# A change to a kernel

A Trainium2 kernel in raw Bass. Each change is traced through the code before it is run; then its result is given, and at the end why.

## The inputs

From the reference program:

~~~python
kernel_name = 'mk_gnn_preln_d4_gnn_r16_1abbb4'
~~~

The reference program's inputs, by name, type and shape:

~~~text
x: float32 [3125, 128]
src: int32 [100000]
dst: int32 [100000]
edge_attr_64: float32 [100000, 64]
edge_weight: float32 [100000]
L0_gnn_W: float32 [3, 128, 128]
L0_gnn_a_src: float32 [3, 128]
L0_gnn_a_dst: float32 [3, 128]
L0_gnn_b: float32 [3, 128]
L1_gnn_mW1: float32 [320, 128]
L1_gnn_mb1: float32 [128]
L1_gnn_mW2: float32 [128, 128]
L1_gnn_mb2: float32 [128]
L1_gnn_mW3: float32 [128, 128]
L1_gnn_mb3: float32 [128]
L1_gnn_uW1: float32 [256, 128]
L1_gnn_ub1: float32 [128]
L1_gnn_uW2: float32 [128, 128]
L1_gnn_ub2: float32 [128]
L1_gnn_gamma: float32 [128]
L1_gnn_beta: float32 [128]
L2_gnn_Wl0: float32 [128, 128]
L2_gnn_bl0: float32 [128]
L2_gnn_Wr0: float32 [128, 128]
L2_gnn_br0: float32 [128]
L2_gnn_att0: float32 [4, 32]
L2_gnn_bias0: float32 [128]
L2_gnn_g0: float32 [128]
L2_gnn_b0: float32 [128]
L2_gnn_Wl1: float32 [128, 128]
L2_gnn_bl1: float32 [128]
L2_gnn_Wr1: float32 [128, 128]
L2_gnn_br1: float32 [128]
L2_gnn_att1: float32 [4, 32]
L2_gnn_bias1: float32 [128]
L2_gnn_g1: float32 [128]
L2_gnn_b1: float32 [128]
L3_gnn_W1: float32 [128, 128]
L3_gnn_b1: float32 [128]
L3_gnn_g1: float32 [128]
L3_gnn_be1: float32 [128]
L3_gnn_W2: float32 [128, 128]
L3_gnn_b2: float32 [128]
L3_gnn_g2: float32 [128]
L3_gnn_be2: float32 [128]
~~~

## The kernel

This version passes the check below. Parts that the changes do not touch are left out, as marked.

~~~python
import concourse.bass as bass
from concourse import mybir
from contextlib import ExitStack, contextmanager
F32 = mybir.dt.float32
I32 = mybir.dt.int32
BF16 = mybir.dt.bfloat16
ALU = mybir.AluOpType
ACT = mybir.ActivationFunctionType
AX = mybir.AxisListType
N = 3125
# ... lines 11 to 34 stand in the diff
def phase(nc, *names):
    sems = [nc.alloc_semaphore(name=f"{n}_{nc.next_id()}") for n in names]
    yield sems
    nc.clear_and_free_semaphores(sems)
    nc.all_engine_barrier()
def buffers(nc, ctx):
    def sb(name, shape, dt=F32):
        return ctx.enter_context(nc.sbuf_tensor(f"{name}_{nc.next_id()}", shape, dt))
    def pb(name, shape, dt=F32):
        return ctx.enter_context(nc.psum_tensor(f"{name}_{nc.next_id()}", shape, dt))
    return sb, pb
def chained(eng, sem):
    count = [0]
    def step(ins):
        count[0] += 1
        ins.then_inc(sem, 1)
        eng.wait_ge(sem, count[0])
        return count[0]
    return step
def wait(eng, sem, value):
    if not isinstance(value, int) or value > 0:
        eng.wait_ge(sem, value)
def group_at(i, r):
    return i + r // RING, r % RING
def pipeline(nc, eng, c, depth, step):
# ... lines 60 to 62 left out
        _, values = nc.values_load_multi_w_load_instructions(
            c.gblk[0:1, bass.ds(g, n)], engines=[eng.engine], min_val=0, max_val=NB - 1,
            skip_runtime_bounds_check_because="the sort counts the blocks that end before a group, NB - 1 at most")
# ... lines 66 to 76 left out
    last = RING * turns + 1
    b = blocks(last, NG - last)
    for s in range(last, NG):
        step(plain(s, b, last))
# ... lines 81 to 270 stand in the diff
                           allow_small_or_imprecise_dtypes=True)
                    g.iota(c.minus_p[:, :], [[0, 1]], base=0, channel_multiplier=-1,
                           allow_small_or_imprecise_dtypes=True)
                    g.memset(c.ones[:, :], 1.0).then_inc(consts, 1)
                    g.memset(c.ident[:, :], 0.0).then_inc(consts, 1)
                    g.wait_ge(consts, 2)
                    g.affine_select(out=c.ident[:, :], in_=c.ident[:, :], compare_op=ALU.not_equal, fill=1.0,
                                    base=0, pattern=[[-1, P]], channel_multiplier=1).then_inc(consts, 1)
                    g.wait_ge(consts, 3)
                    g.tensor_copy(c.identb[:, :], c.ident[:, :])
def normalise(nc, c, x, out, relu=True, scale=None, shift=None, add_to=None, elu=False):
    with ExitStack() as ctx:
        sb, pb = buffers(nc, ctx)
# ... lines 284 to 290 left out
        rows = sb("ln_rows", [BN, 2, D])
# ... lines 292 to 298 left out
                def _(sp):
                    if not plain:
                        sp.dma_start(rows[:, 0, :], scale.partition_broadcast(BN)).then_inc(rows_in, 16)
                        sp.dma_start(rows[:, 1, :], shift.partition_broadcast(BN)).then_inc(rows_in, 16)
# ... lines 303 to 349 left out
        sb, pb = buffers(nc, ctx)
# ... lines 351 to 398 left out
                def _(sp):
                    if table is not None:
                        sp.wait_ge(added, NB)
                        sp.dma_start(table.rearrange("(b p) f -> p b f", p=BN), out[:, :, 0:table_cols]) \
                            .then_inc(stored, 16)
                        sp.wait_ge(stored, 16)
# ... lines 405 to 429 left out
        ins = pe.matmul(ps[0:BN, q * P:(q + 1) * P], c.dlob[:, bass.ds(g, 1), q].to_broadcast([P, BN]), c.identb[:, :],
                        start=True, stop=True)
    return ins
def one_hot(ve, c, out, g, weight=None):
# ... lines 434 to 438 left out
        ins = ve.tensor_scalar(out[:, k, :], c.iota[:, :], c.dlo[:, bass.ds(g, 1), k], weight(k), ALU.is_equal, ALU.mult)
    return ins
GA = 131
GW = 136
PART = 2 * GA
PARTS = 3
def gat_pass(nc, c, table):
    with ExitStack() as ctx:
        sb, pb = buffers(nc, ctx)
        rows = [sb(f"rows{r}", [P, TG, GW]) for r in range(RING)]
        idxb = [sb(f"idxb{r}", [P, TG], I32) for r in range(RING)]
        dist = sb("dist", [BN, GE])
        hott = [sb(f"hott{r}", [BN, GE], BF16) for r in range(RING)]
        pen = [sb(f"pen{k}", [BN, GE]) for k in range(2)]
        hotp = [sb(f"hotp{k}", [P, TG, BN]) for k in range(2)]
        parts = sb("parts", [P, TG, PARTS], BF16)
        srow = sb("srow", [TG * PARTS, P], BF16)
        sel = sb("sel", [TG * PARTS, TG, BN], BF16)
        junk = sb("junk", [BN, GE])
# ... lines 458 to 659 left out
        sb, pb = buffers(nc, ctx)
# ... lines 661 to 668 left out
                def _(sp):
                    sp.dma_start(wx[:, 0:D], w).then_inc(w_in, 16)
                    with nc.allow_non_contiguous_dma("one column"):
                        sp.dma_start(a2[:, 0:1], a_src.rearrange("(f a) -> f a", a=1)).then_inc(w_in, 16)
                        sp.dma_start(a2[:, 1:2], a_dst.rearrange("(f a) -> f a", a=1)).then_inc(w_in, 16)
                @block.tensor
                def _(pe):
                    pe.wait_ge(w_in, 48)
                    pe.transpose(pw[:, :], wx[:, 0:D], c.ident[:, :]).then_inc(w_turned, 1)
                    pe.wait_ge(w_out, 1)
                    pe.matmul(pa[:, :], wt[:, :], a2[:, :], start=True, stop=True).then_inc(wa, 1)
# ... lines 680 to 690 left out
        parts = c.rows[:, :, :].bitcast(BF16)
# ... lines 692 to 705 left out
                def _(sp):
                    sp.wait_ge(split, 1)
                    sp.dma_start(table.rearrange("(b p) f -> p b f", p=BN), c.rows[:, :, :]).then_inc(stored, 16)
                    sp.wait_ge(stored, 16)
def gat_norm(nc, c, bias, out, add_to=None):
    with ExitStack() as ctx:
        sb, pb = buffers(nc, ctx)
# ... lines 713 to 719 left out
        ps = [pb(f"ps_bn{k}", [BN, D]) for k in range(2)]
        with phase(nc, "v", "b_in", "z_ready", "mean_ready", "centred", "squared", "var_ready", "std_ready") as \
                (v, b_in, z_ready, mean_ready, centred, squared, var_ready, std_ready):
            with nc.Block() as block:
                @block.sync
                def _(sp):
                    sp.dma_start(bias_r[:, 0, :], bias.partition_broadcast(BN)).then_inc(b_in, 16)
                @block.vector
                def _(ve):
# ... lines 729 to 734 left out
                    ve.tensor_tensor(z[:, :, :], z[:, :, :], bias_r[:, :, :].to_broadcast(full), ALU.add).then_inc(z_ready, 1)
                    ve.wait_ge(mean_ready, 1)
                    step(ve.tensor_scalar(mean[:, 0, :], ps[0][:, :], 1.0 / N, None, ALU.mult))
                    ve.tensor_tensor(z[:, :, :], z[:, :, :], mean[:, :, :].to_broadcast(full), ALU.subtract).then_inc(centred, 1)
# ... lines 739 to 746 left out
                def _(act):
                    act.wait_ge(centred, 1)
                    act.activation(sq[:, :, :], z[:, :, :], ACT.Square).then_inc(squared, 1)
                    act.wait_ge(var_ready, 1)
                    act.activation(std[:, 0, :], ps[1][:, :], ACT.Sqrt, bias=eps[:, 0:1], scale=1.0 / N).then_inc(std_ready, 1)
                @block.tensor
                def _(pe):
# ... lines 754 to 760 stand in the diff
        with nc.Block() as block:
            @block.sync
            def _(sp):
                for dst, src in pairs:
                    sp.dma_start(dst, src).then_inc(loaded, 16)
                sp.wait_ge(loaded, 16 * len(pairs))
MA = D + 2
def mlp_pass(nc, c, table, recs, w1, b1, w2, b2):
    with ExitStack() as ctx:
        sb, pb = buffers(nc, ctx)
        rows = [sb(f"rows{r}", [P, TG, D]) for r in range(RING)]
        feat = [sb(f"feat{r}", [P, TG, EF]) for r in range(RING)]
        idxb = [sb(f"idxb{r}", [P, TG], I32) for r in range(RING)]
        hot = [sb(f"hot{r}", [P, TG, BN]) for r in range(RING)]
        dist = sb("dist", [BN, GE])
        hott = [sb(f"hott{k}", [BN, GE], BF16) for k in range(2)]
# ... lines 777 to 783 left out
        b2r = sb("b2r", [P, 1, D])
        ps_tgt = pb("ps_tgt", [P, 512])
        ps_featt = pb("ps_featt", [P, 512])
# ... lines 787 to 793 stand in the diff
                (idx_ready, in0, in1, in2, in3, in4, in5, in6, in7, feat0, feat1, feat2, feat3, feat4, feat5, feat6, feat7, w_in, ones_set,
                 hot_ready, tgt_ready, dist_ready, hott_ready, featt_ready, featt_out,
                 sum1, gelu1, sum2, biased, wcol, gelu2, agg_done, acc_done, begun):
            rows_in, feat_in = (in0, in1, in2, in3, in4, in5, in6, in7), (feat0, feat1, feat2, feat3, feat4, feat5, feat6, feat7)
            with nc.Block() as block:
                @block.gpsimd
                def _(g):
                    gather_rows(g, table, rows, idxb, idx_ready, rows_in, agg_done, begun)
                @block.sync
                def _(sp):
                    sp.dma_start(w1c[:, :], w1[2 * D:2 * D + EF, :]).then_inc(w_in, 16)
                    sp.dma_start(w2s[:, :], w2).then_inc(w_in, 16)
                    with nc.allow_non_contiguous_dma("one column"):
                        sp.dma_start(b1c[:, :], b1.rearrange("(f a) -> f a", a=1)).then_inc(w_in, 16)
                    sp.dma_start(b2r[:, 0, :], b2.partition_broadcast(P)).then_inc(w_in, 16)
                    def load(i, r):
                        wait(sp, featt_ready, RING * i + r - RING + 1)
                        sp.dma_start(feat[r][:, :, :], rv[:, bass.ds(RING * i + r, 1), :, 0:EF] if not isinstance(i, int)
                                     else rv[:, RING * i + r, :, 0:EF]).then_inc(feat_in[r], 16)
# ... lines 813 to 820 left out
                def _(pe):
                    pe.wait_ge(w_in, 64)
                    pe.wait_ge(ones_set, 2)
                    def step(stages):
                        last, mid, first = stages
# ... lines 826 to 931 left out
def gatv2_pass(nc, c, table, att):
    with ExitStack() as ctx:
        sb, pb = buffers(nc, ctx)
        SC = TG * HEADS
        CUT = SC + HEADS
        rows = [sb(f"rows{r}", [P, TG, D]) for r in range(RING)]
        idxb = [sb(f"idxb{r}", [P, TG], I32) for r in range(RING)]
        hot = [sb(f"hot{r}", [P, TG, BN]) for r in range(RING)]
        hott = [sb(f"hott{r}", [BN, GE], BF16) for r in range(RING)]
# ... lines 941 to 945 left out
        parts = [sb(f"parts{k}", [P, P], BF16) for k in range(2)]
# ... lines 947 to 949 left out
        junk = [sb(f"junk{k}", [BN, GE]) for k in range(2)]
# ... lines 951 to 990 left out
                def _(sp):
                    with nc.allow_non_contiguous_dma("one column"):
                        sp.dma_start(attc[:, :], att.rearrange("h (f a) -> (h f) a", a=1)).then_inc(w_in, 16)
# ... lines 994 to 1221 left out
def gcn_pass(nc, c, table):
    with ExitStack() as ctx:
        sb, pb = buffers(nc, ctx)
        rows = [sb(f"rows{r}", [P, TG, D]) for r in range(RING)]
        idxb = [sb(f"idxb{r}", [P, TG], I32) for r in range(RING)]
        hot = [sb(f"hot{k}", [P, TG, BN]) for k in range(2)]
        ps_acc = [pb(f"ps_acc{k}", [BN, 512]) for k in range(2)]
        with phase(nc, "idx_ready", "in0", "in1", "in2", "in3", "in4", "in5", "in6", "in7", "hot_ready", "agg_done", "acc_done", "begun") as \
                (idx_ready, in0, in1, in2, in3, in4, in5, in6, in7, hot_ready, agg_done, acc_done, begun):
            rows_in = (in0, in1, in2, in3, in4, in5, in6, in7)
            with nc.Block() as block:
                @block.gpsimd
                def _(g):
                    gather_rows(g, table, rows, idxb, idx_ready, rows_in, agg_done, begun)
                @block.scalar
                def _(act):
                    first_idx(act, c, idxb, idx_ready)
                    def step(stages):
                        if stages[0]:
                            next_idx(act, c, idxb, idx_ready, rows_in, *stages[0][0:2])
                    pipeline(nc, act, None, 2, step)
                @block.vector
                def _(ve):
                    def step(stages):
                        last, first = stages
# ... lines 1247 to 1251 left out
                        if last:
# ... lines 1253 to 1256 left out
                            ve.tensor_tensor(c.acc[:, bass.ds(b, 1), 0:D], c.acc[:, bass.ds(b, 1), 0:D],
                                             ps_acc[k][:, 0:D].unsqueeze(1), ALU.add).then_inc(acc_done, 1)
                    pipeline(nc, ve, c, 2, step)
                @block.tensor
                def _(pe):
                    def step(stages):
                        if stages[0]:
                            i, r, _ = stages[0]
                            g, k = RING * i + r, r % 2
                            pe.wait_ge(rows_in[r], (i + 1) * (16 * TG))
                            pe.wait_ge(hot_ready, g + 1)
# ... lines 1268 to 1279 left out
def vector_steps(nc, build):
    with phase(nc, "v") as (v,):
        with nc.Block() as block:
            @block.vector
            def _(ve):
                build(ve, chained(ve, v))
def gnn_kernel(nc, a, out):
# ... lines 1287 to 1295 stand in the diff
        c.x = sb("x", full)
        c.h = sb("h", full)
        c.idx = sb("idx", [P, NG + RING, TG], I32)
        c.dlo = sb("dlo", [P, NG, TG])
        c.dlob = sb("dlob", [P, NG, TG], BF16)
        c.wgt = sb("wgt", [P, NG, TG])
        c.gblk = sb("gblk", [1, NG], I32)
        c.iota = sb("iota", [P, BN])
        c.ident = sb("ident", [P, P])
        c.identb = sb("identb", [P, P], BF16)
        c.minus_p = sb("minus_p", [P, 1])
        c.ones = sb("ones_pp", [P, P])
        c.acc = sb("acc", [BN, NB, GW])
# ... lines 1309 to 1317 stand in the diff
            for l in range(3):
                gat_tables(nc, c, c.h, a["L0_gnn_W"][l], a["L0_gnn_a_src"][l], a["L0_gnn_a_dst"][l], gat_tab)
                gat_pass(nc, c, gat_tab)
                gat_norm(nc, c, a["L0_gnn_b"][l], c.h, add_to=c.x if l == 2 else None)
        normalise(nc, c, c.x, c.h)
        with ExitStack() as layer:
# ... lines 1324 to 1329 left out
            add = lb("add", full)
            cnt = lb("cnt", [BN, 2, NB])
# ... lines 1332 to 1338 left out
            def before(ve, step):
# ... lines 1340 to 1395 left out
        with ExitStack() as layer:
# ... lines 1397 to 1407 left out
                    def _(ve):
                        step = chained(ve, v)
                        step(ve.tensor_scalar(has[:, :], c.deg[:, :], 0.0, None, ALU.is_gt))
                        ve.tensor_scalar(dinv[:, :], c.deg[:, :], 1e-12, None, ALU.max).then_inc(deg_ready, 1)
                        ve.wait_ge(root_ready, 1)
                        step(ve.reciprocal(dinv[:, :], dinv[:, :]))
                        step(ve.tensor_tensor(dinv[:, :], dinv[:, :], has[:, :], ALU.mult))
                    @block.scalar
                    def _(act):
                        act.wait_ge(deg_ready, 1)
                        act.activation(dinv[:, :], dinv[:, :], ACT.Sqrt).then_inc(root_ready, 1)
            for l in range(2):
# ... lines 1420 to 1426 left out
                vector_steps(nc, after)
                n = str(l + 1)
                normalise(nc, c, c.other, c.h, scale=a["L3_gnn_g" + n], shift=a["L3_gnn_be" + n],
                          add_to=c.x if l == 1 else None)
        with phase(nc, "stored") as (stored,):
# ... lines 1432 to 1439 stand in the diff
    from concourse import mybir as _mybir
    from concourse.bass_utils import run_bass_kernel_spmd as _run
    nc = _bacc.Bacc("TRN2", target_bir_lowering=False, num_devices=1)
# ... lines 1443 to 1451 left out
~~~

## The check

Each version is built for the chip and then run in the instruction-level simulator with its race detector on. The run must end, and the outputs must be finite and agree with the reference within bounds. A version can fail by a data race, a semaphore race, a deadlock, NaN or inf, wrong values, a read of memory that it has not written, or a refusal by the build. The simulator fills memory that was never written with NaN and refuses most reads of bytes that still belong to an earlier tile.

## Change 1, to the kernel above

~~~diff
--- before.py
+++ after.py
@@ -11,24 +11,29 @@
 E = 100000
 D = 128
 P = 128
-BN = 125
-NB = N // BN
+BN = 128
+NB = (N + BN - 1) // BN
+NODES = NB * BN
+REST = N - (NB - 1) * BN
+CELLS = NB
 TG = 4
 GE = TG * P
 NG = (E + NB * (GE - 1)) // GE
 SLOTS = NG * GE
-EP = 125
-EC = E // EP
+ET = 784
+LT = E - (P - 1) * ET
+HT = 16
+SEG = 7
 EF = 64
 META = 4
 REC = EF + META
 SC_T = 8
-LD_G = 11
 RING = 8
 HEADS = 4
 HD = D // HEADS
 EPS = 1e-5
 BIG = float(2 ** 100)
+OUTSIDE = -1048576.0
 class Chip:
     pass
 @contextmanager
@@ -81,190 +86,336 @@
 def sort_edges(nc, c, src, dst, w, ea, recs):
     with ExitStack() as ctx:
         sb, pb = buffers(nc, ctx)
-        FR = SLOTS // P // 8
+        vals = sb("vals", [P, ET, 2], BF16)
+        meta = sb("meta", [P, ET, META])
+        iota32 = sb("iota32", [P, 32], BF16)
+        before = sb("before", [CELLS, ET + 1, NB])
+        base = sb("base", [CELLS, NB])
+        gend = sb("gend", [CELLS, NB])
+        count_cells(nc, c, src, dst, w, recs, vals, meta, iota32, before, base, gend)
+        scatter_records(nc, c, ea, recs, vals, meta, iota32, before, base, gend)
+def edge_pieces(load, flat, tile):
+    head = flat[0:(P - 1) * ET].rearrange("(p t) -> p t", p=P - 1)
+    load(tile[0:112, :], head[0:112, :])
+    load(tile[112:P - 1, :], head[112:P - 1, :])
+    load(tile[P - 1:P, 0:LT], flat[(P - 1) * ET:E].rearrange("(p t) -> p t", p=1))
+def count_cells(nc, c, src, dst, w, recs, vals, meta, iota32, before, base, gend):
+    with ExitStack() as ctx:
+        sb, pb = buffers(nc, ctx)
+        FR = SLOTS // P // 16
         blank = sb("blank", [P, FR, REC])
-        dst_i = sb("dst_i", [EP, EC], I32)
-        src_i = sb("src_i", [EP, EC], I32)
-        w_f = sb("w_f", [EP, EC])
-        dst_f = sb("dst_f", [EP, EC])
-        blk = sb("blk", [EP, EC])
-        off = sb("off_by", [EP, EC])
-        oh = sb("oh", [EP, EC])
-        ones = sb("ones", [EP, EC])
-        scan = sb("scan", [EP, EC])
-        rank = sb("rank", [EP, EC])
-        tmp_i = sb("tmp_i", [EP, EC], I32)
-        pos = sb("pos", [EP, EC], I32)
-        meta = sb("meta", [EP, EC, META])
-        bid = sb("bid", [EP, NB])
-        upper = sb("upper", [EP, EP])
-        tot = sb("tot", [EP, NB])
-        cnt = sb("cnt", [EP, NB])
-        fl = sb("fl", [EP, NB])
-        fl_i = sb("fl_i", [EP, NB], I32)
-        gt = sb("gt", [EP, NB])
-        gend = sb("gend", [EP, NB])
-        base = sb("base", [EP, NB])
+        dst_i = sb("dst_i", [P, ET], I32)
+        src_i = sb("src_i", [P, ET], I32)
+        w_f = sb("w_f", [P, ET])
+        blk_i = sb("blk_i", [P, ET], I32)
+        low_i = sb("low_i", [P, ET], I32)
+        blk_f = sb("blk_f", [P, ET])
+        ones = sb("ones", [CELLS, SEG * HT])
+        upper = sb("upper", [CELLS, CELLS])
+        hot = [sb(f"hot{k}", [P, HT, 2, 32], BF16) for k in range(2)]
+        cnt = sb("cnt", [CELLS, NB])
+        cnt_i = sb("cnt_i", [CELLS, NB], I32)
+        fl = sb("fl", [CELLS, NB])
+        ps_h = [pb(f"ps_h{k}", [CELLS, 512]) for k in range(2)]
+        ps_b = pb("ps_b", [CELLS, 2, NB])
+        with phase(nc, "edges_in", "src_in", "w_in", "blanked", "blank_set", "consts", "cleared", "v", "vals_ready",
+                   "hot_ready", "counted", "counts_out", "tot_ready", "cnt_ready") as \
+                (edges_in, src_in, w_in, blanked, blank_set, consts, cleared, v, vals_ready,
+                 hot_ready, counted, counts_out, tot_ready, cnt_ready):
+            with nc.Block() as block:
+                @block.sync
+                def _(sp):
+                    sp.wait_ge(cleared, 3)
+                    edge_pieces(lambda to, of: sp.dma_start(to, of).then_inc(edges_in, 16), dst, dst_i)
+                    edge_pieces(lambda to, of: sp.dma_start(to, of).then_inc(src_in, 16), src, src_i)
+                    edge_pieces(lambda to, of: sp.dma_start(to, of).then_inc(w_in, 16), w, w_f)
+                    sp.wait_ge(blank_set, 4)
+                    for k in range(16):
+                        rows = P * FR
+                        sp.dma_start(recs[k * rows:(k + 1) * rows, :].rearrange("(p a) f -> p a f", p=P),
+                                     blank[:, :, :]).then_inc(blanked, 16)
+                    sp.wait_ge(blanked, 16 * 16)
+                @block.gpsimd
+                def _(g):
+                    g.iota(iota32[:, :], [[1, 32]], base=0, channel_multiplier=0,
+                           allow_small_or_imprecise_dtypes=True).then_inc(consts, 1)
+                    g.memset(ones[:, :], 1.0).then_inc(consts, 1)
+                    g.memset(upper[:, :], 1.0).then_inc(consts, 1)
+                    g.wait_ge(consts, 3)
+                    g.affine_select(out=upper[:, :], in_=upper[:, :], compare_op=ALU.is_gt, fill=0.0,
+                                    base=0, pattern=[[1, CELLS]], channel_multiplier=-1).then_inc(consts, 1)
+                    g.memset(blank[:, :, :], 0.0).then_inc(blank_set, 1)
+                    g.wait_ge(blank_set, 1)
+                    g.memset(blank[:, :, EF + 1:EF + 2], -1.0).then_inc(blank_set, 1)
+                    g.memset(blank[:, :, EF + 3:EF + 4], OUTSIDE).then_inc(blank_set, 1)
+                    g.memset(before[:, 0:1, :], 0.0).then_inc(blank_set, 1)
+                @block.vector
+                def _(ve):
+                    step = chained(ve, v)
+                    ve.memset(dst_i[:, :], 1 << 20).then_inc(cleared, 1)
+                    ve.memset(src_i[:, :], 1 << 20).then_inc(cleared, 1)
+                    ve.memset(w_f[:, :], 0.0).then_inc(cleared, 1)
+                    ve.wait_ge(edges_in, 48)
+                    step(ve.tensor_scalar(blk_i[:, :], dst_i[:, :], 7, None, ALU.arith_shift_right))
+                    ve.tensor_copy(vals[:, :, 1], blk_i[:, :])
+                    step(ve.tensor_copy(blk_f[:, :], blk_i[:, :]))
+                    ve.wait_ge(src_in, 48)
+                    step(ve.tensor_scalar(low_i[:, :], src_i[:, :], 7, None, ALU.arith_shift_right))
+                    step(ve.tensor_copy(vals[:, :, 0], low_i[:, :]))
+                    ve.wait_ge(consts, 4)
+                    ve.wait_ge(blank_set, 4)
+                    def seen(q):
+                        ve.wait_ge(counts_out, SEG * (q + 1))
+                        for b in range(NB):
+                            if q:
+                                start = before[:, q * SEG * HT, b:b + 1]
+                                ve.wait_ge(v, before_seg)
+                            span = before[:, q * SEG * HT + 1:(q + 1) * SEG * HT + 1, b]
+                            ins = ve.tensor_tensor_scan(span, ones[:, :], span, start if q else 0.0, ALU.mult, ALU.add)
+                        return step(ins)
+                    before_seg = 0
+                    for n in range(ET // HT):
+                        wait(ve, counted, n - 1)
+                        ve.tensor_tensor(hot[n % 2][:, :, :, :].rearrange("p t a j -> p (t a) j"),
+                                         iota32[:, :].unsqueeze(1).to_broadcast([P, 2 * HT, 32]),
+                                         vals[:, n * HT:(n + 1) * HT, :].rearrange("p t a -> p (t a)").unsqueeze(2)
+                                         .to_broadcast([P, 2 * HT, 32]), ALU.is_equal).then_inc(hot_ready, 1)
+                        if n % SEG == SEG - 1 and n > SEG:
+                            before_seg = seen(n // SEG - 1)
+                    before_seg = seen(ET // HT // SEG - 1)
+                    ve.tensor_copy(cnt[:, :], before[:, ET, :]).then_inc(tot_ready, 1)
+                    ve.wait_ge(w_in, 48)
+                    ve.tensor_copy(meta[:, :, 2], w_f[:, :])
+                    ve.wait_ge(cnt_ready, 1)
+                    step(ve.tensor_scalar(cnt_i[:, :], ps_b[:, 1, :], float(GE - 1), None, ALU.add))
+                    step(ve.tensor_scalar(cnt_i[:, :], cnt_i[:, :], 9, None, ALU.arith_shift_right))
+                    step(ve.tensor_copy(fl[:, :], cnt_i[:, :]))
+                    step(ve.tensor_tensor_scan(gend[:, :], ones[:, 0:NB], fl[:, :], 0.0, ALU.mult, ALU.add))
+                    step(ve.tensor_tensor(base[:, :], gend[:, :], fl[:, :], ALU.subtract))
+                    step(ve.scalar_tensor_tensor(base[:, :], base[:, :], float(GE), ps_b[:, 0, :], ALU.mult, ALU.add))
+                    step(ve.tensor_copy(c.base[:, :], base[:, :]))
+                    step(ve.tensor_copy(c.tot[:, :], cnt[:, :]))
+                    step(ve.tensor_copy(meta[:, :, 0], src_i[:, :]))
+                    step(ve.scalar_tensor_tensor(meta[:, :, 3], blk_f[:, :], float(NODES), meta[:, :, 0], ALU.mult, ALU.add))
+                    step(ve.tensor_scalar(low_i[:, :], dst_i[:, :], P - 1, None, ALU.bitwise_and))
+                    step(ve.tensor_copy(meta[:, :, 1], low_i[:, :]))
+                @block.tensor
+                def _(pe):
+                    for n in range(ET // HT):
+                        pe.wait_ge(hot_ready, n + 1)
+                        wait(pe, counts_out, n - 1)
+                        for t in range(HT):
+                            ins = pe.matmul(ps_h[n % 2][:, t * NB:(t + 1) * NB], hot[n % 2][:, t, 0, 0:CELLS],
+                                            hot[n % 2][:, t, 1, 0:NB], start=True, stop=True)
+                        ins.then_inc(counted, 1)
+                    pe.wait_ge(consts, 4)
+                    pe.wait_ge(tot_ready, 1)
+                    pe.matmul(ps_b[:, 0, :], upper[:, :], cnt[:, :], start=True, stop=True)
+                    pe.matmul(ps_b[:, 1, :], ones[:, 0:CELLS], cnt[:, :], start=True, stop=True).then_inc(cnt_ready, 1)
+                @block.scalar
+                def _(act):
+                    for n in range(ET // HT):
+                        act.wait_ge(counted, n + 1)
+                        act.activation(before[:, 1 + n * HT:1 + (n + 1) * HT, :].rearrange("p t b -> p (t b)"),
+                                       ps_h[n % 2][:, 0:HT * NB], ACT.Copy).then_inc(counts_out, 1)
+def scatter_records(nc, c, ea, recs, vals, meta, iota32, before, base, gend):
+    BATCHES = ET // SC_T
+    with ExitStack() as ctx:
+        sb, pb = buffers(nc, ctx)
+        hot = [sb(f"hot{k}", [P, SC_T, 2, 32], BF16) for k in range(2)]
+        hott = [sb(f"hott{k}", [64, SC_T * P]) for k in range(2)]
+        lower = sb("lower", [P, P])
+        identb = sb("identb", [P, P], BF16)
+        junk = sb("junk", [P, SC_T, P])
+        rank = [sb(f"rank{k}", [P, SC_T]) for k in range(2)]
+        own = sb("own", [P, SC_T, NB])
+        prior = [sb(f"prior{k}", [P, SC_T]) for k in range(2)]
+        recb = [sb(f"recb{k}", [P, SC_T, REC]) for k in range(2)]
+        idxb = [sb(f"idxb{k}", [P, SC_T], I32) for k in range(2)]
         gid = sb("gid", [1, NG])
         gsum = sb("gsum", [1, NG])
-        recb = [sb(f"recb{k}", [EP, SC_T, REC]) for k in range(2)]
-        idxb = [sb(f"idxb{k}", [EP, SC_T], I32) for k in range(2)]
-        ps = pb("ps_cnt", [EP, 2, NB])
-        with phase(nc, "edges_in", "blanked", "blank_set", "consts", "v", "bin_hot", "bin_tot", "bin_scan",
-                   "bin_rank", "tot_ready", "cnt_ready", "pos_ready", "ea_in0", "ea_in1", "meta_in",
-                   "idx_in", "scattered0", "scattered1", "begun") as \
-                (edges_in, blanked, blank_set, consts, v, bin_hot, bin_tot, bin_scan, bin_rank, tot_ready,
-                 cnt_ready, pos_ready, ea_in0, ea_in1, meta_in, idx_in, scattered0, scattered1, begun):
+        ps_t = [pb(f"ps_t{k}", [64, SC_T * P], BF16) for k in range(2)]
+        ps_g = [pb(f"ps_g{k}", [P, SC_T, P]) for k in range(2)]
+        ps_p = [pb(f"ps_p{k}", [P, SC_T, 64]) for k in range(2)]
+        head = ea[0:(P - 1) * ET, :].rearrange("(p t) f -> p t f", p=P - 1)
+        tail = ea[(P - 1) * ET:E, :].rearrange("(p t) f -> p t f", p=1)
+        with phase(nc, "consts", "hot_ready", "turned", "hott_out", "same_ready", "prior_ready", "ranked", "owned", "prior_out",
+                   "idx_ready", "ea_in0", "ea_in1", "meta_in", "scattered0", "scattered1", "v", "begun") as \
+                (consts, hot_ready, turned, hott_out, same_ready, prior_ready, ranked, owned, prior_out,
+                 idx_ready, ea_in0, ea_in1, meta_in, scattered0, scattered1, v, begun):
             ea_in, scattered = (ea_in0, ea_in1), (scattered0, scattered1)
             with nc.Block() as block:
                 @block.sync
                 def _(sp):
-                    sp.dma_start(dst_i[:, :], dst.rearrange("(p t) -> p t", p=EP)).then_inc(edges_in, 16)
-                    sp.dma_start(src_i[:, :], src.rearrange("(p t) -> p t", p=EP)).then_inc(edges_in, 16)
-                    sp.dma_start(w_f[:, :], w.rearrange("(p t) -> p t", p=EP)).then_inc(edges_in, 16)
-                    ea_v = ea.rearrange("(p t) f -> p t f", p=EP)
-                    sp.wait_ge(blank_set, 2)
-                    for k in range(8):
-                        rows = P * FR
-                        sp.dma_start(recs[k * rows:(k + 1) * rows, :].rearrange("(p a) f -> p a f", p=P),
-                                     blank[:, :, :]).then_inc(blanked, 16)
-                    with sp.Fori(0, EC // SC_T // 2) as i:
+                    def load(i, k, last):
+                        n = 2 * i + k
+                        sp.wait_ge(scattered[k], i * (16 * SC_T))
+                        at = bass.ds(n * SC_T, SC_T)
+                        sp.dma_start(recb[k][0:112, :, 0:EF], head[0:112, at, :]).then_inc(ea_in[k], 16)
+                        sp.dma_start(recb[k][112:P - 1, :, 0:EF], head[112:P - 1, at, :]).then_inc(ea_in[k], 16)
+                        if last:
+                            sp.dma_start(recb[k][P - 1:P, :, 0:EF], tail[:, at, :]).then_inc(ea_in[k], 16)
+                    with sp.Fori(0, LT // SC_T // 2) as i:
                         for k in range(2):
-                            sp.wait_ge(scattered[k], i * (16 * SC_T))
-                            sp.dma_start(recb[k][:, :, 0:EF], ea_v[:, bass.ds((2 * i + k) * SC_T, SC_T), :]) \
-                                .then_inc(ea_in[k], 16)
+                            load(i, k, True)
+                    with sp.Fori(LT // SC_T // 2, BATCHES // 2) as i:
+                        for k in range(2):
+                            load(i, k, False)
                 @block.gpsimd
                 def _(g):
-                    g.memset(blank[:, :, :], 0.0).then_inc(blank_set, 1)
-                    g.wait_ge(blank_set, 1)
-                    g.memset(blank[:, :, EF + 1:EF + 2], -1.0).then_inc(blank_set, 1)
-                    g.memset(upper[:, :], 1.0).then_inc(consts, 1)
-                    g.memset(ones[:, :], 1.0).then_inc(consts, 1)
-                    g.iota(bid[:, :], [[1, NB]], base=0, channel_multiplier=0,
-                           allow_small_or_imprecise_dtypes=True).then_inc(consts, 1)
+                    g.memset(lower[:, :], 1.0).then_inc(consts, 1)
+                    g.memset(identb[:, :], 0.0).then_inc(consts, 1)
                     g.iota(gid[:, :], [[1, NG]], base=0, channel_multiplier=0,
                            allow_small_or_imprecise_dtypes=True).then_inc(consts, 1)
-                    g.wait_ge(consts, 4)
-                    g.affine_select(out=upper[:, :], in_=upper[:, :], compare_op=ALU.is_gt, fill=0.0,
-                                    base=0, pattern=[[1, EP]], channel_multiplier=-1).then_inc(consts, 1)
-                    g.wait_ge(blanked, 16 * 8)
-                    with g.Fori(0, EC // SC_T // 2) as i:
+                    g.wait_ge(consts, 3)
+                    g.affine_select(out=lower[:, :], in_=lower[:, :], compare_op=ALU.is_gt, fill=0.0,
+                                    base=0, pattern=[[-1, P]], channel_multiplier=1).then_inc(consts, 1)
+                    g.affine_select(out=identb[:, :], in_=identb[:, :], compare_op=ALU.not_equal, fill=1.0,
+                                    base=0, pattern=[[-1, P]], channel_multiplier=1).then_inc(consts, 1)
+                    def scatter(i, k, rows, loads):
+                        n = 2 * i + k
+                        g.wait_ge(ea_in[k], loads)
+                        g.wait_ge(meta_in, n + 1)
+                        g.wait_ge(idx_ready, n + 1)
+                        g.sem_inc(begun, 1)
+                        for t in range(SC_T):
+                            g.indirect_dma_start(
+                                out=recs[:, :], out_offset=bass.IndirectOffsetOnAxis(ap=idxb[k][0:rows, t:t + 1], axis=0),
+                                in_=recb[k][0:rows, t, :], in_offset=None).then_inc(scattered[k], 16)
+                    with g.Fori(0, LT // SC_T // 2) as i:
                         for k in range(2):
-                            g.wait_ge(ea_in[k], (i + 1) * 16)
-                            g.wait_ge(meta_in, 2 * i + k + 1)
-                            g.wait_ge(idx_in, 2 * i + k + 1)
-                            g.sem_inc(begun, 1)
-                            for t in range(SC_T):
-                                g.indirect_dma_start(
-                                    out=recs[:, :], out_offset=bass.IndirectOffsetOnAxis(ap=idxb[k][:, t:t + 1], axis=0),
-                                    in_=recb[k][:, t, :], in_offset=None).then_inc(scattered[k], 16)
+                            scatter(i, k, P, (i + 1) * 48)
+                    with g.Fori(LT // SC_T // 2, BATCHES // 2) as i:
+                        for k in range(2):
+                            scatter(i, k, P - 1, i * 32 + (32 + 16 * (LT // SC_T // 2)))
                     for k in range(2):
-                        g.wait_ge(scattered[k], (EC // SC_T // 2) * 16 * SC_T)
+                        g.wait_ge(scattered[k], (BATCHES // 2) * 16 * SC_T)
                 @block.tensor
                 def _(pe):
                     pe.wait_ge(consts, 5)
-                    pe.wait_ge(tot_ready, 1)
-                    pe.matmul(ps[:, 0, :], upper[:, :], tot[:, :], start=True, stop=True)
-                    pe.matmul(ps[:, 1, :], ones[:, 0:EP], tot[:, :], start=True, stop=True).then_inc(cnt_ready, 1)
+                    with pe.Fori(0, BATCHES // 2) as i:
+                        for k in range(2):
+                            n = 2 * i + k
+                            pe.wait_ge(hot_ready, n + 1)
+                            pe.sem_inc(begun, 1)
+                            for t in range(SC_T):
+                                ins = pe.transpose(ps_t[k][:, t * P:(t + 1) * P],
+                                                   hot[k][:, t, :, :].rearrange("p a j -> p (a j)"), identb[:, :])
+                            ins.then_inc(turned, 1)
+                            pe.wait_ge(hott_out, n + 1)
+                            pe.wait_ge(prior_out, n)
+                            for t in range(SC_T):
+                                cols = hott[k][:, t * P:(t + 1) * P]
+                                ins = pe.matmul(ps_g[k][:, t, :], cols, cols, start=True, stop=True)
+                            ins.then_inc(same_ready, 1)
+                            for t in range(SC_T):
+                                cols = hott[k][0:CELLS, t * P:(t + 1) * P]
+                                pe.matmul(ps_p[k][:, t, 0:NB], cols, before[:, bass.ds(n * SC_T + t, 1), :]
+                                          .rearrange("p a b -> p (a b)"), start=True, stop=False)
+                                ins = pe.matmul(ps_p[k][:, t, 0:NB], cols, base[:, :], start=False, stop=True)
+                            ins.then_inc(prior_ready, 1)
+                @block.scalar
+                def _(act):
+                    with act.Fori(0, BATCHES // 2) as i:
+                        for k in range(2):
+                            n = 2 * i + k
+                            act.wait_ge(turned, n + 1)
+                            act.activation(hott[k][:, :], ps_t[k][:, :], ACT.Copy).then_inc(hott_out, 1)
+                            act.wait_ge(scattered[k], i * (16 * SC_T))
+                            act.activation(recb[k][:, :, EF:REC], meta[:, bass.ds(n * SC_T, SC_T), :],
+                                           ACT.Copy).then_inc(meta_in, 1)
                 @block.vector
                 def _(ve):
+                    ve.wait_ge(consts, 5)
+                    def mark(n, k):
+                        ve.wait_ge(prior_ready, n - 1)
+                        ve.tensor_tensor(hot[k][:, :, :, :].rearrange("p t a j -> p (t a) j"),
+                                         iota32[:, :].unsqueeze(1).to_broadcast([P, 2 * SC_T, 32]),
+                                         vals[:, bass.ds(n * SC_T, SC_T), :].rearrange("p t a -> p (t a)").unsqueeze(2)
+                                         .to_broadcast([P, 2 * SC_T, 32]), ALU.is_equal).then_inc(hot_ready, 1)
+                    def place(i, k):
+                        n = 2 * i + k
+                        ve.wait_ge(same_ready, n + 1)
+                        for t in range(SC_T):
+                            ins = ve.scalar_tensor_tensor(junk[:, t, :], ps_g[k][:, t, :], 2.0, lower[:, :], ALU.is_equal,
+                                                          ALU.mult, accum_out=rank[k][:, t:t + 1])
+                        ins.then_inc(ranked, 1)
+                        ve.wait_ge(prior_ready, n + 1)
+                        ve.tensor_tensor(own[:, :, :], ps_p[k][:, :, 0:NB], hot[k][:, :, 1, 0:NB], ALU.mult) \
+                            .then_inc(owned, 1)
+                        ve.wait_ge(owned, n + 1)
+                        ve.tensor_reduce(prior[k][:, :], own[:, :, :], AX.X, ALU.add).then_inc(prior_out, 1)
+                        ve.wait_ge(prior_out, n + 1)
+                        ve.wait_ge(ranked, n + 1)
+                        ve.wait_ge(scattered[k], i * (16 * SC_T))
+                        ve.tensor_tensor(idxb[k][:, :], prior[k][:, :], rank[k][:, :], ALU.add).then_inc(idx_ready, 1)
+                    for k in range(2):
+                        ve.tensor_tensor(hot[k][:, :, :, :].rearrange("p t a j -> p (t a) j"),
+                                         iota32[:, :].unsqueeze(1).to_broadcast([P, 2 * SC_T, 32]),
+                                         vals[:, k * SC_T:(k + 1) * SC_T, :].rearrange("p t a -> p (t a)").unsqueeze(2)
+                                         .to_broadcast([P, 2 * SC_T, 32]), ALU.is_equal).then_inc(hot_ready, 1)
+                    with ve.Fori(0, BATCHES // 2 - 1) as i:
+                        for k in range(2):
+                            place(i, k)
+                            mark(2 * i + k + 2, k)
+                    for k in range(2):
+                        place(BATCHES // 2 - 1, k)
                     step = chained(ve, v)
-                    ve.wait_ge(edges_in, 48)
-                    step(ve.tensor_copy(dst_f[:, :], dst_i[:, :]))
-                    step(ve.tensor_scalar(blk[:, :], dst_f[:, :], 1.0 / BN, None, ALU.mult))
-                    step(ve.tensor_copy(tmp_i[:, :], blk[:, :]))
-                    step(ve.tensor_copy(blk[:, :], tmp_i[:, :]))
-                    step(ve.scalar_tensor_tensor(off[:, :], blk[:, :], -float(BN), dst_f[:, :], ALU.mult, ALU.add))
-                    step(ve.scalar_tensor_tensor(blk[:, :], off[:, :], 0.0, blk[:, :], ALU.is_lt, ALU.subtract))
-                    step(ve.tensor_scalar(blk[:, :], blk[:, :], -1.0, None, ALU.mult))
-                    step(ve.scalar_tensor_tensor(off[:, :], blk[:, :], -float(BN), dst_f[:, :], ALU.mult, ALU.add))
-                    step(ve.scalar_tensor_tensor(blk[:, :], off[:, :], float(BN), blk[:, :], ALU.is_ge, ALU.add))
-                    step(ve.scalar_tensor_tensor(meta[:, :, 1], blk[:, :], -float(BN), dst_f[:, :], ALU.mult, ALU.add))
-                    step(ve.tensor_copy(meta[:, :, 0], src_i[:, :]))
-                    step(ve.tensor_copy(meta[:, :, 2], w_f[:, :]))
-                    step(ve.memset(meta[:, :, 3], 0.0))
-                    ve.wait_ge(consts, 5)
-                    with ve.Fori(0, NB) as b:
-                        ve.wait_ge(bin_tot, b)
-                        ve.tensor_scalar(oh[:, :], blk[:, :], bid[:, bass.ds(b, 1)], None, ALU.is_equal) \
-                            .then_inc(bin_hot, 1)
-                        ve.wait_ge(bin_hot, b + 1)
-                        ve.tensor_reduce(tot[:, bass.ds(b, 1)], oh[:, :], AX.X, ALU.add).then_inc(bin_tot, 1)
-                    ve.wait_ge(bin_tot, NB)
-                    ve.memset(gsum[:, :], 0.0).then_inc(tot_ready, 1)
-                    ve.wait_ge(tot_ready, 1)
-                    ve.wait_ge(cnt_ready, 1)
-                    step(ve.tensor_scalar(cnt[:, :], ps[:, 1, :], float(GE - 1), 1.0 / GE, ALU.add, ALU.mult))
-                    step(ve.tensor_copy(fl_i[:, :], cnt[:, :]))
-                    step(ve.tensor_copy(fl[:, :], fl_i[:, :]))
-                    step(ve.tensor_tensor(gt[:, :], fl[:, :], cnt[:, :], ALU.is_gt))
-                    step(ve.tensor_tensor(fl[:, :], fl[:, :], gt[:, :], ALU.subtract))
-                    step(ve.tensor_tensor_scan(gend[:, :], ones[:, 0:NB], fl[:, :], 0.0, ALU.mult, ALU.add))
-                    step(ve.tensor_tensor(base[:, :], gend[:, :], fl[:, :], ALU.subtract))
-                    step(ve.scalar_tensor_tensor(base[:, :], base[:, :], float(GE), ps[:, 0, :], ALU.mult, ALU.add))
-                    with ve.Fori(0, NB) as b:
-                        ve.wait_ge(bin_rank, b)
-                        ve.tensor_scalar(oh[:, :], blk[:, :], bid[:, bass.ds(b, 1)], None, ALU.is_equal) \
-                            .then_inc(bin_hot, 1)
-                        ve.wait_ge(bin_hot, b + (NB + 1))
-                        ve.tensor_tensor_scan(scan[:, :], ones[:, :], oh[:, :], base[:, bass.ds(b, 1)],
-                                              ALU.mult, ALU.add).then_inc(bin_scan, 1)
-                        ve.wait_ge(bin_scan, b + 1)
-                        ve.sem_inc(begun, 1)
-                        ve.copy_predicated(rank[:, :], oh[:, :].bitcast(I32), scan[:, :]).then_inc(bin_rank, 1)
-                    ve.wait_ge(bin_rank, NB)
-                    ve.tensor_scalar(pos[:, :], rank[:, :], -1.0, None, ALU.add).then_inc(pos_ready, 1)
+                    step(ve.memset(gsum[:, :], 0.0))
                     for b in range(NB - 1):
                         step(ve.scalar_tensor_tensor(gsum[:, :], gid[:, :], gend[0:1, b:b + 1], gsum[:, :],
                                                      ALU.is_ge, ALU.add))
                     step(ve.tensor_copy(c.gblk[:, :], gsum[:, :]))
-                @block.scalar
-                def _(act):
-                    act.wait_ge(pos_ready, 1)
-                    with act.Fori(0, EC // SC_T // 2) as i:
-                        for k in range(2):
-                            act.wait_ge(scattered[k], i * (16 * SC_T))
-                            act.activation(recb[k][:, :, EF:REC], meta[:, bass.ds((2 * i + k) * SC_T, SC_T), :],
-                                           ACT.Copy).then_inc(meta_in, 1)
-                            act.activation(idxb[k][:, :], pos[:, bass.ds((2 * i + k) * SC_T, SC_T)],
-                                           ACT.Copy).then_inc(idx_in, 1)
 def load_meta(nc, c, recs):
+    WHOLE = NG * TG // P
+    parts = [P] * WHOLE + [NG * TG - WHOLE * P]
     with ExitStack() as ctx:
         sb, pb = buffers(nc, ctx)
-        rb = [sb(f"rb{k}", [P, LD_G, TG, REC]) for k in range(2)]
-        rv = recs.rearrange("(g p k) f -> p g (k f)", p=P, k=TG)
-        with phase(nc, "rows_in0", "rows_in1", "src_out", "dst_out", "w_out", "consts") as \
-                (in0, in1, src_out, dst_out, w_out, consts):
+        rb = [sb(f"rb{k}", [P, P, REC]) for k in range(2)]
+        mt = [sb(f"mt{k}", [P, 3, P]) for k in range(2)]
+        ps = [pb(f"ps_mt{k}", [P, 3, P]) for k in range(2)]
+        rv = recs.rearrange("(c p) f -> c (p f)", p=P)
+        with phase(nc, "rows_in0", "rows_in1", "picked", "turned", "src_out", "dst_out", "consts") as \
+                (in0, in1, picked, turned, src_out, dst_out, consts):
             rows_in = (in0, in1)
             with nc.Block() as block:
                 @block.sync
                 def _(sp):
-                    with sp.Fori(0, NG // LD_G // 2) as i:
-                        for k in range(2):
-                            if k == 0:
-                                sp.wait_ge(src_out, 2 * i)
-                                sp.wait_ge(dst_out, 2 * i)
-                                sp.wait_ge(w_out, 2 * i)
-                            sp.dma_start(rb[k][:, :, :, :].rearrange("p g k f -> p g (k f)"),
-                                         rv[:, bass.ds((2 * i + k) * LD_G, LD_G), :]).then_inc(rows_in[k], 16)
-                @block.scalar
-                def _(act):
-                    with act.Fori(0, NG // LD_G // 2) as i:
-                        for k in range(2):
-                            act.wait_ge(rows_in[k], (i + 1) * 16)
-                            act.activation(c.idx[:, bass.ds((2 * i + k) * LD_G, LD_G), :], rb[k][:, :, :, EF],
-                                           ACT.Copy).then_inc(src_out, 1)
+                    for n, rows in enumerate(parts):
+                        wait(sp, picked, 3 * (n - 1))
+                        sp.dma_start(rb[n % 2][0:rows, :, :].rearrange("c p f -> c (p f)"), rv[n * P:n * P + rows, :]) \
+                            .then_inc(rows_in[n % 2], 16)
                 @block.vector
                 def _(ve):
                     ve.memset(c.idx[:, NG:NG + RING, :], 0)
-                    with ve.Fori(0, NG // LD_G // 2) as i:
-                        for k in range(2):
-                            ve.wait_ge(rows_in[k], (i + 1) * 16)
-                            ve.tensor_copy(c.dlo[:, bass.ds((2 * i + k) * LD_G, LD_G), :], rb[k][:, :, :, EF + 1]) \
-                                .then_inc(dst_out, 1)
-                            ve.tensor_copy(c.dlob[:, bass.ds((2 * i + k) * LD_G, LD_G), :], rb[k][:, :, :, EF + 1])
-                            ve.tensor_copy(c.wgt[:, bass.ds((2 * i + k) * LD_G, LD_G), :], rb[k][:, :, :, EF + 2]) \
-                                .then_inc(w_out, 1)
+                    for n, rows in enumerate(parts):
+                        ve.wait_ge(rows_in[n % 2], (n // 2 + 1) * 16)
+                        wait(ve, turned, n - 1)
+                        for m in range(3):
+                            ve.tensor_copy(mt[n % 2][0:rows, m, :], rb[n % 2][0:rows, :, EF + m]).then_inc(picked, 1)
+                        ve.wait_ge(turned, n + 1)
+                        cols = c.dlo[:, :, :].rearrange("p g k -> p (g k)")[:, n * P:n * P + rows]
+                        ve.tensor_copy(cols, ps[n % 2][:, 1, 0:rows])
+                        colsb = c.dlob[:, :, :].rearrange("p g k -> p (g k)")[:, n * P:n * P + rows]
+                        ve.tensor_copy(colsb, ps[n % 2][:, 1, 0:rows]).then_inc(dst_out, 1)
+                @block.scalar
+                def _(act):
+                    for n, rows in enumerate(parts):
+                        act.wait_ge(turned, n + 1)
+                        cols = c.idx[:, :, :].rearrange("p g k -> p (g k)")[:, n * P:n * P + rows]
+                        act.activation(cols, ps[n % 2][:, 0, 0:rows], ACT.Copy)
+                        wcols = c.wgt[:, :, :].rearrange("p g k -> p (g k)")[:, n * P:n * P + rows]
+                        act.activation(wcols, ps[n % 2][:, 2, 0:rows], ACT.Copy).then_inc(src_out, 1)
+                @block.tensor
+                def _(pe):
+                    pe.wait_ge(consts, 3)
+                    for n, rows in enumerate(parts):
+                        pe.wait_ge(picked, 3 * (n + 1))
+                        wait(pe, src_out, n - 1)
+                        wait(pe, dst_out, n - 1)
+                        for m in range(3):
+                            ins = pe.transpose(ps[n % 2][:, m, 0:rows], mt[n % 2][0:rows, m, :], c.ident[0:rows, 0:rows])
+                        ins.then_inc(turned, 1)
                 @block.gpsimd
                 def _(g):
                     g.iota(c.iota[:, :], [[1, BN]], base=0, channel_multiplier=0,
@@ -754,7 +905,8 @@
                     for k, (x, ready, done) in enumerate(((z, z_ready, mean_ready), (sq, squared, var_ready))):
                         pe.wait_ge(ready, 1)
                         for b in range(NB):
-                            ins = pe.matmul(ps[k][:, :], c.ones[0:BN, 0:BN], x[:, b, :], start=b == 0, stop=b == NB - 1)
+                            rows = BN if b < NB - 1 else REST
+                            ins = pe.matmul(ps[k][:, :], c.ones[0:rows, 0:BN], x[0:rows, b, :], start=b == 0, stop=b == NB - 1)
                         ins.then_inc(done, 1)
 def load_rows(nc, pairs):
     with phase(nc, "loaded") as (loaded,):
@@ -787,7 +939,7 @@
         ps_1 = [pb(f"ps_1{k}", [D, 512]) for k in range(2)]
         ps_2 = [pb(f"ps_2{k}", [P, TG, D]) for k in range(2)]
         ps_acc = [pb(f"ps_acc{k}", [BN, 512]) for k in range(2)]
-        rv = recs.rearrange("(g p k) f -> p g k f", p=P, k=TG)
+        rv = recs.rearrange("(g k p) f -> p g k f", p=P, k=TG)
         with phase(nc, "idx_ready", "in0", "in1", "in2", "in3", "in4", "in5", "in6", "in7", "feat0", "feat1", "feat2", "feat3", "feat4", "feat5", "feat6", "feat7", "w_in", "ones_set",
                    "hot_ready", "tgt_ready", "dist_ready", "hott_ready", "featt_ready", "featt_out",
                    "sum1", "gelu1", "sum2", "biased", "wcol", "gelu2", "agg_done", "acc_done", "begun") as \
@@ -1287,9 +1439,10 @@
     c = Chip()
     dram = lambda name, rows, cols: nc.dram_tensor(name, (rows, cols), F32, kind="Internal").ap()
     recs = dram("records", SLOTS, REC)
-    gat_tab = dram("gat_table", N, GW)
-    src_tab = dram("source_table", N, D)
-    nodes = lambda ap: ap.rearrange("(b p) f -> p b f", p=BN)
+    gat_tab = dram("gat_table", NODES, GW)
+    src_tab = dram("source_table", NODES, D)
+    whole = lambda ap: ap[0:N - REST, :].rearrange("(b p) f -> p b f", p=BN)
+    rest = lambda ap: ap[N - REST:N, :]
     full = [BN, NB, D]
     with ExitStack() as ctx:
         sb, pb = buffers(nc, ctx)
@@ -1309,9 +1462,12 @@
         c.st = sb("st", [BN, NB, 2])
         c.deg = sb("deg", [BN, NB])
         c.other = sb("other", full)
+        c.base = sb("base", [CELLS, NB])
+        c.tot = sb("tot", [CELLS, NB])
         sort_edges(nc, c, a["src"], a["dst"], a["edge_weight"], a["edge_attr_64"], recs)
         load_meta(nc, c, recs)
-        load_rows(nc, [(c.x[:, :, :], nodes(a["x"]))])
+        vector_steps(nc, lambda ve, step: step(ve.memset(c.x[:, NB - 1, :], 0.0)))
+        load_rows(nc, [(c.x[:, 0:NB - 1, :], whole(a["x"])), (c.x[0:REST, NB - 1, :], rest(a["x"]))])
         normalise(nc, c, c.x, c.h)
         with ExitStack() as layer:
             c.rows = buffers(nc, layer)[0]("rows", [BN, NB, GW])
@@ -1432,8 +1588,9 @@
             with nc.Block() as block:
                 @block.sync
                 def _(sp):
-                    sp.dma_start(nodes(out), c.x[:, :, :]).then_inc(stored, 16)
-                    sp.wait_ge(stored, 16)
+                    sp.dma_start(whole(out), c.x[:, 0:NB - 1, :]).then_inc(stored, 16)
+                    sp.dma_start(rest(out), c.x[0:REST, NB - 1, :]).then_inc(stored, 16)
+                    sp.wait_ge(stored, 32)
 def kernel(**inputs):
     import numpy as _np
     import concourse.bacc as _bacc
~~~

### Trace

1. The hunks, in order.
 - Constants: `BN` 125→128, `NB` = 25, `NODES` = 3200, `REST` = 3125 − 3072 = 53, `ET` = 784, `LT` = 100000 − 127·784 = 432. `NG` stays 220, `SLOTS` 112640.
 - `count_cells` is new: `vals`, `meta`, `before`, `base`, `gend`; PSUM `ps_h` ×2, `ps_b`; fourteen semaphores.
 - `scatter_records` is new: `hot`, `hott`, `ps_t`, `ps_g`, `ps_p`, two-part `Fori` loops.
 - `load_meta` becomes transposes through `ps_mt`.
 - `gat_norm` sums only `rows` partitions of the last block.
 - `mlp_pass` reads `recs` as `(g k p)`.
 - `gnn_kernel`: tables of `NODES` rows, `whole`/`rest`, a memset of `c.x`, `c.base`, `c.tot`.

2. Space. Persistent tiles come to about 67.6 KB. `sort_edges` holds 3136 + 12544 + 64 + 78500 + 200 = 94444. `count_cells` adds about 38.7 KB (`blank` is 55·68·4 = 14960, six edge tiles 18816, `hot` 4096). The total is near 200800 bytes of about 208 KiB, so it fits. `scatter_records` adds only about 22 KB. Its PSUM is 2·2 KiB + 2·4 KiB + 2·2 KiB = 16 KiB, exactly eight banks.

3. Are all edge bytes written? The three memsets raise `cleared` to 3 and `sp.wait_ge(cleared, 3)` orders the loads after them. Three pieces cover partitions 0–111, 112–126 and 432 columns of 127; the waits are 48 each. Padding keeps 1<<20, block 8192, which matches none of the 32 columns of `iota32`.

4. The counting loop has 49 batches. DVE's `wait(ve, counted, n - 1)` frees `hot[n % 2]`; at n=2 it needs batch 0 counted. PE's `wait(pe, counts_out, n - 1)` frees `ps_h`. Each batch fills 16·25 = 400 columns, inside one bank. `seen` runs at n = 13, 20, …, 48 for q = 0..5 and once more for q = 6. `seen(0)` needs `counts_out` 7, which batches 0–6 supply without DVE. At n=48 `seen(5)` needs 42, also available. No wait cycle appears.

5. Does the scan read an unwritten start? `before[:, 0:1, :]` is memset under `blank_set` 4, and for q = 0 the scan starts from the constant 0.0; for q>0 the start is index 112q, the last entry of the previous segment, waited for by `ve.wait_ge(v, before_seg)`. Only the last of 25 scans increments `v`; VectorE's queue is strict FIFO, so the last increment covers the others. The scan turns index t+1 into the count through column t, so index t counts strictly earlier columns.

6. Base. `upper` keeps 1 where f − p > 0, so `ps_b[:, 0, :]` is the count of lower source cells and `ps_b[:, 1, :]` the total. Adding 511 and shifting by 9 is an exact ceiling. The integer shifts have int32 input and output; raw-bit mode covers them. Each STT has at most one PSUM input.

7. The scatter semaphores. `LT // SC_T` = 54, so 27 trips carry three loads and 22 carry two. At i=26 the wait is 27·48 = 1296; at i=27 it is 864 + 32 + 432 = 1328 = 1296 + 32; at i=48, 1536 + 464 = 2000 = 1296 + 22·32. From column 432 on, partition 127 is left out with `P - 1` rows. `scattered[k]` gains 128 a trip and each next load waits for `i * (16 * SC_T)`.

8. Can the four engines lock? PE n needs `hot_ready` n+1, `hott_out` n+1, `prior_out` n. DVE `place` n needs PE n, and `mark` n+2 follows `place` n. ACT's `scattered[k]` wait comes after its `hott_out` increment and concerns batch n−2, whose index DVE has already placed. Two first marks plus 96 in the loop give 98. The order advances.

9. Buffer reuse. `hot[k]` is rewritten after `prior_ready` n+1 and after `own` was formed. `hott[k]` is rewritten after `turned`, and those transposes follow the earlier matmuls; the Trainium skill's tensor page says MATMULs complete in program order. `ps_g` and `ps_p` are protected by `pe.wait_ge(prior_out, n)`. `ps_t` is protected by the earlier `hott_out` wait.

10. PSUM groups in `ps_p`: each t runs start=True then start=False before the next t begins. The PSUM page says a start clears the whole bank's bits but not its data, so finished columns survive.

11. Values: `hott` holds source one-hots in rows 0–31 and destination ones in 32–63, so a product of 2 means the same pair. `lower` keeps f<p. Prior plus rank is a unique slot. That `accum_out` sums is taken from its evident use; the Trainium skill does not name its reduction.

12. `load_meta`: 880 chunks are six of 128 and one of 112. Chunk c = 4g + k, so record (4g+k)·128 + p lands at (p, g, k), matching the new `rv`. `rb` reuse waits for `picked` 3(n−1). PE's `src_out` and `dst_out` waits n−1 free `ps[n % 2]`. `pe.wait_ge(consts, 3)` meets the third increment, after the identity is filled.

13. Suspicion: after `turned` n+1, DVE reads `ps[n % 2][:, 1, ...]` while ACT reads columns 0 and 2 of the same tile. The PSUM page counts a ScalarE read beside a VectorE read in one bank as a hardware collision. Nothing orders these two. Both only read, so no bytes conflict; whether the checker's detector treats two reads as a conflict is not shown. In addition `ps_mt` is 1536 bytes per tile; if two tiles packed without padding, PE's next batch could share a bank with ACT's reads. The bank placement is not printed. This stays open.

14. Padding rows. `c.x[:, NB - 1, :]` is zeroed behind a barrier before the loads; 53 rows are then overwritten. `gat_norm` leaves out padding with `x[0:rows, b, :]`, and the GCN code has a `1e-12` floor. The GAT division for a node without edges is in left-out lines; a NaN there could poison one-hot matmuls. No printed line shows this failure.

15. Output: `whole` and `rest` give 32 on `stored`, which is awaited. The blank records cover 16·7040 rows, all complete before scattering.

16. Weighing: counts, waits and addressing close on the printed lines. The riskiest new access is the pair of concurrent reads of `ps_mt`; the later overwriting is closed by the `src_out` and `dst_out` waits, but the read pair itself is not. A bank-conflict report is the leading possible failure, and NaN from padded nodes second. The forecast is a pass with moderate confidence.

Verdict before the run: it passes the check (chance of passing: 64 in 100).

### Result

The version failed with a data race.

~~~text
PsumBankConflict: PSUM bank conflict (core 0): Activation READ(ps_mt0_2385) and the earlier DVE READ(ps_mt0_2385) both use PSUM bank 0, partitions 0-31, and nothing orders them: the earlier instruction is DVE instruction #1454 and engine Activation is only synchronized with DVE instructions through #1452.
Prior Instruction I-2418 : DVE TensorCopy out=[dt.bfloat16@dlob_53_set:[[880, 128], [1, 128]]] in=[dt.float32@ps_mt0_2385_set+128:[[384, 128], [1, 128]]]  update:S[dst_out_2392]++1
Current Instruction I-2469 : ACT Activation wait:S[turned_2390]>=1 out=[dt.int32@idx_51_set:[[912, 128], [1, 128]]] in=[dt.float32@ps_mt0_2385_set:[[384, 128], [1, 128]], 0, 1, 0] func=ActivationFunctionType.Copy 
~~~

## Trying a fix

Step 13 found this read pair and its packing doubt. I-2418 is the DVE copy into `dlob` (#1454), I-2469 the ACT copy into `idx`; ACT knows DVE only through #1452. ACT must await `dst_out`; each `ps_mt` tile gets 512 columns.

~~~diff
--- before.py
+++ after.py
@@ -374,5 +374,5 @@
         rb = [sb(f"rb{k}", [P, P, REC]) for k in range(2)]
         mt = [sb(f"mt{k}", [P, 3, P]) for k in range(2)]
-        ps = [pb(f"ps_mt{k}", [P, 3, P]) for k in range(2)]
+        ps = [pb(f"ps_mt{k}", [P, 4, P]) for k in range(2)]
         rv = recs.rearrange("(c p) f -> c (p f)", p=P)
         with phase(nc, "rows_in0", "rows_in1", "picked", "turned", "src_out", "dst_out", "consts") as \
@@ -403,4 +403,5 @@
                     for n, rows in enumerate(parts):
                         act.wait_ge(turned, n + 1)
+                        act.wait_ge(dst_out, n + 1)
                         cols = c.idx[:, :, :].rearrange("p g k -> p (g k)")[:, n * P:n * P + rows]
                         act.activation(cols, ps[n % 2][:, 0, 0:rows], ACT.Copy)
~~~

`dst_out` reaches n + 1 after both DVE reads of batch n, so both ACT reads follow them. DVE awaits nothing from ACT for batch n, and PE's wait on `src_out` n - 1 concerns older batches, so no cycle forms. PSUM use becomes 4 KiB of 16 KiB. The remaining risk is a fault in later phases that this stop hid, such as NaN from padded nodes; a pass is more likely than not. Chance of passing: 68 in 100.

The patched version passed the check.

The run confirms that ordering ScalarE's reads behind `dst_out` cures the fault; the patched version was not run on a chip. "ACT must await `dst_out`" is too strong: separate banks for the three slices would also do. The patch gives up the overlap of both engines' reads of one batch. The widening to `[P, 4, P]` was not run alone.

## Why change 1 failed

The Trainium skill's PSUM page decides the case: two engines must be ordered within one bank and quadrant, read against read included. Before the change both engines copied from `rb` in SBUF, so no PSUM bank was shared. A chip would be harmed too: by that page, overlapping ScalarE and VectorE reads raise `PSUM_COLLISION` and mostly return wrong data.

The trace in hindsight. Step 13 found the exact pair, noted 1536 bytes and cited the collision rule, then left it open: "whether the checker's detector treats two reads as a conflict is not shown". The check's wording does not mention PSUM banks, but the page that the step cites already counts reads against reads, and the run reported the pair as a data race. "Both only read, so no bytes conflict" applies a byte test where the rule goes by bank and quadrant. `act.wait_ge(turned, n + 1)` and `ve.wait_ge(turned, n + 1)`, with no wait between the readers, decided it before the run. Step 16 then forecast a pass over an unclosed step.

Step 13's second worry, PE sharing a bank through packing, is not in the report; in the patched version each tile is 2048 bytes long, the size of one bank. Step 14's NaN worry concerns lines that the patch leaves alone; the patched version passed in the simulator. The recounted sums in steps 2, 4 and 7 hold.

To carry over. When a change lets two engines access PSUM, find the 2 KiB bank and the 32-partition quadrants of each access: accesses in the same bank and quadrant need an order between the engines, even where both only read and their bytes are disjoint. Otherwise they must be placed in separate banks or quadrants.
